# A change to a kernel

A Trainium2 kernel in raw Bass. Each change is traced through the code before it is run; then its result is given, and at the end why.

## The inputs

From the reference program:

~~~python
kernel_name = 'mk_gps_d1_gnn_r32_6e814c'
~~~

The reference program's inputs, by name, type and shape:

~~~text
x: float32 [3125, 256]
src: int32 [50000]
dst: int32 [50000]
L0_gnn_W: float32 [8, 256, 256]
L0_gnn_att_src: float32 [8, 256]
L0_gnn_att_dst: float32 [8, 256]
L0_gnn_bias_gat: float32 [8, 256]
L0_gnn_gate_weights: float32 [8]
L0_gnn_ln_gamma: float32 [256]
L0_gnn_ln_beta: float32 [256]
L0_gnn_Wo: float32 [256, 256]
L0_gnn_bo: float32 [256]
L0_mix_w_norm1: float32 [256]
L0_mix_w_qkv: float32 [256, 768]
L0_mix_w_out: float32 [256, 256]
L0_mix_b_out: float32 [256]
L0_mix_w_norm2: float32 [256]
L0_ffn_gate_w: float32 [256, 16]
L0_ffn_gate_b: float32 [16]
L0_ffn_w1: float32 [16, 256, 512]
L0_ffn_b1: float32 [16, 512]
L0_ffn_w2: float32 [16, 512, 256]
L0_ffn_b2: float32 [16, 256]
L0_ffn_gamma: float32 [256]
L0_ffn_beta: float32 [256]
~~~

## The kernel

This version passes the check below. Parts that the changes do not touch are left out, as marked.

~~~python
from contextlib import ExitStack
import concourse.bass as bass
from concourse import mybir
P = 128
N, D, H = 3125, 256, 8
KD = D // P
NT = -(-N // P)
NP = NT * P
LAST = N - (NT - 1) * P
NE = 50000
CHUNKS = -(-NE // P)
DW = P // H
# ... lines 13 to 26 left out
BIG = 1e30
QH = 8
HD = D // QH
E, F, FK = 16, 512, 512 // P
# ... lines 31 to 36 stand in the diff
I32, U32 = mybir.dt.int32, mybir.dt.uint32
ALU = mybir.AluOpType
ACT = mybir.ActivationFunctionType
AX = mybir.AxisListType
ds = bass.ds
class Count:
    def __init__(self, sem, n=1, base=0):
        self.sem, self.n, self.base = sem, n, base
    def at(self, t, k=None):
        return self.base + t * self.n + (self.n if k is None else k)
    def again(self, tiles):
        return Count(self.sem, self.n, self.at(tiles - 1))
    def then(self, tiles, n=1):
        return Count(self.sem, n, self.at(tiles - 1))
def wait(eng, count, t, k=None):
    v = count.at(t, k)
    if not isinstance(v, int) or v > 0:
        eng.wait_ge(count.sem, v)
def pipeline(eng, n, stages, U=2, extra=2, between=None):
    L = max(lag for lag, _ in stages)
    start = L + extra
    turns = (n - start) // U
    for tau in range(start):
        for lag, stage in stages:
            if 0 <= tau - lag < n:
                t = tau - lag
                stage(t, t % U, t // U)
    if between:
        between()
    with eng.Fori(0, turns) as i:
        for u in range(U):
            for lag, stage in stages:
                t = start + u - lag
                stage(i * U + t, t % U, i + t // U)
    for tau in range(start + turns * U, n + L):
        for lag, stage in stages:
            if 0 <= tau - lag < n:
                t = tau - lag
                stage(t, t % U, t // U)
def tile(T, t, lo, hi):
    return T[:, t, lo:hi] if isinstance(t, int) else T[:, ds(t, 1), lo:hi].rearrange("p t f -> p (t f)")
def col(T, t, n=1):
    return T[:, t * n:t * n + n] if isinstance(t, int) else T[:, ds(t * n, n)]
def row(T, t):
    return T[t * P:(t + 1) * P, :] if isinstance(t, int) else T[ds(t * P, P), :]
def at_row(ap):
    return bass.IndirectOffsetOnAxis(ap=ap, axis=0)
class Line:
    def __init__(self, sem):
        self.sem, self.n = sem, 0
    def on(self, eng):
        self.eng = eng
        return self
    def do(self, ins):
        ins.then_inc(self.sem, 1)
        self.n += 1
        self.eng.wait_ge(self.sem, self.n)
class Loads:
    def __init__(self, sem):
        self.sem, self.n = sem, 0
    def expect(self, n):
        self.n += n
    def wait(self, eng, but=0):
        eng.wait_ge(self.sem, 16 * (self.n - but))
def build(nc, a, out):
    with ExitStack() as top:
        def dram(name, shape, dt=F32):
            return nc.dram_tensor(name, shape, dt, kind="Internal").ap()
        def sb(name, shape, dt=F32, ctx=top):
            return ctx.enter_context(nc.sbuf_tensor(name, shape, dt))
        def ps(ctx, name, shape=(P, 512)):
            return ctx.enter_context(nc.psum_tensor(name, list(shape), F32))
        def sem(name):
            return top.enter_context(nc.semaphore(name))
# ... lines 111 to 117 stand in the diff
        o = 4 * P
        iota16, step_no = cst[:, o:o + 16], cst[:, o + 16:o + 16 + SJ]
        o += 16 + SJ
        tile_win, dst_no = cst[:, o:o + 2 * NT].rearrange("p (j t) -> p j t", t=NT), cst[:, o + 2 * NT:o + 2 * NT + 1]
# ... lines 122 to 124 left out
        from_end, part_row = cst[:, o:o + E], cst[:, o + E:o + 2 * E]
# ... lines 126 to 132 left out
        picks = sb("picks", [P, NT, REC])
# ... lines 134 to 136 left out
        y_all = both_y.rearrange("p (t f) -> p t f", f=D)
# ... lines 138 to 147 left out
        consts = Loads(sem("consts_loaded"))
        moves = Loads(sem("sp_moved"))
        s_gate = sem("s_gate")
# ... lines 151 to 160 left out
        with ExitStack() as ctx:
# ... lines 162 to 209 left out
            normed, copied, xT_ps, xT_sb = (Count(sem(n)) for n in ("normed", "copied", "xT_ps", "xT_sb"))
            qkv_ps, elu_e, v_sb = Count(sem("qkv_ps")), Count(sem("elu_e")), Count(sem("v_sb"), 2)
            qk_sb, a_sb, kv_done = Count(sem("qk_sb"), 2), Count(sem("a_sb"), 2), Count(sem("kv_done"))
            qT_ps, qT_sb = Count(sem("qT_ps")), Count(sem("qT_sb"))
            with nc.Block() as block:
                @block.sync
                def _(sp):
# ... lines 217 to 242 left out
                def _(pool):
                    pool.memset(xna[:, :, AS + H:RW], 0.0)
                    pool.memset(xna[:, :, ONE:ONE + 1], 1.0).then_inc(ones_in, 1)
                    pool.wait_ge(rows_ready, 1)
                    for j in range(SJ):
                        pool.indirect_dma_start(gsd[:, j, :], None, a["dst_chunk"][:, :], at_row(rowc[:, 0, j:j + 1])).then_inc(s_gsd, 16)
                    pool.wait_ge(s_gsd, 16 * SJ)
                    with nc.allow_non_contiguous_dma(reason="a word of each step"):
                        pool.dma_start(step_chunk[0, :].rearrange("(p j) -> p j", j=SJ), rowc[:, 0, :].bitcast(I32)).then_inc(s_chunk_row, 16)
                        pool.dma_start(step_chunk[1, :].rearrange("(p j) -> p j", j=SJ), gsd[:, :, P + 1]).then_inc(s_chunk_row, 16)
                    pool.wait_ge(s_chunk_row, 32)
                    pool.dma_start(chunk_row[:, :, :], step_chunk.rearrange("(o i) n -> o i n", o=1)).then_inc(s_chunk_row, 16)
                    pool.wait_ge(s_W, 32)
                    pool.wait_ge(s_att, 32)
                    for i in range(2):
                        pool.tensor_tensor(tmpW[:, 1 + i, :, :], W[:, 1, :, :], A[:, i, :, :], ALU.mult).then_inc(v_prod, 1)
                @block.scalar
                def _(act):
# ... lines 261 to 295 left out
                def _(pe):
# ... lines 297 to 325 left out
                    def kv(t, c, r):
                        wait(pe, qk_sb, t)
                        wait(pe, v_sb, t)
                        first, last = isinstance(t, int) and t == 0, isinstance(t, int) and t == NT - 1
# ... lines 330 to 345 left out
                def _(dve):
# ... lines 347 to 474 left out
        with ExitStack() as ctx:
# ... lines 476 to 489 left out
            after = sb("after", [P, P], ctx=ctx)
# ... lines 491 to 523 left out
            on = sb("on", [P, D], ctx=ctx)
# ... lines 525 to 557 left out
            with nc.Block() as block:
                @block.gpsimd
                def _(pool):
                    for j in range(SJ):
                        pool.indirect_dma_start(gad[:, j, :], None, ad_rows.rearrange("(w d) h -> w (d h)", d=DW), at_row(rowc[:, 1, j:j + 1])).then_inc(s_gad, 16)
                    def landed(k):
                        pool.wait_ge(s_rows[k % len(s_rows)], 16 * (k // len(s_rows) + 1))
                        pool.sem_inc(fetched, 1)
                    for k in range(CHUNKS):
                        if k >= len(s_rows):
                            landed(k - len(s_rows))
                        if k >= RING and k % FETCH == 0:
                            steps = pool.value_load(free_at[0:1, k // FETCH:k // FETCH + 1], min_val=1, max_val=GROUPS * G)
                            pool.wait_ge(prod.sem, steps)
                            pool.sem_inc(s_gate, 1)
                        pool.indirect_dma_start(rows[:, k % RING, :], None, node_rows[:, :], at_row(srcT[:, k:k + 1])).then_inc(s_rows[k % len(s_rows)], 16)
                    for k in range(CHUNKS - len(s_rows), CHUNKS):
                        landed(k)
                @block.vector
                def _(dve):
# ... lines 578 to 706 left out
                def _(act):
# ... lines 708 to 770 left out
                def _(pe):
# ... lines 772 to 863 left out
                def _(sp):
# ... lines 865 to 907 left out
                    sp.dma_start(md_rows.rearrange("(j p d) m -> p j (d m)", p=P, d=DW), mdT.rearrange("p j d i h -> p j (d i h)")).then_inc(moves.sem, 16)
                    moves.wait(sp)
# ... lines 910 to 913 left out
        with ExitStack() as ctx:
# ... lines 915 to 924 left out
            with nc.Block() as block:
                @block.sync
                def _(sp):
                    for k in range(KD):
                        sp.dma_start(W[:, k, :, :], a["W"][:, k * P:(k + 1) * P, :].rearrange("h p d -> p h d")).then_inc(moves.sem, 16)
                    moves.expect(KD)
                    sp.wait_ge(s_mdw, 32)
                    sp.dma_start(md_win.rearrange("(j p d) m -> p j (d m)", p=P, d=DW), mdw[:, :, :]).then_inc(moves.sem, 16)
                    moves.expect(1)
                    moves.wait(sp)
                    sp.dma_start(mdg[:, :, :, :], md_win[0:NP, :].rearrange("(t p) (i h) -> p t i h", p=P, h=H)).then_inc(moves.sem, 16)
                    moves.expect(1)
                @block.gpsimd
                def _(pool):
                    for j in range(2):
                        pool.indirect_dma_start(mdw[:, j, :], None, md_rows.rearrange("(s d) m -> s (d m)", d=DW), at_row(last_step[:, j:j + 1])).then_inc(s_mdw, 16)
                @block.scalar
                def _(act):
                    act.dma_start(wn2[:, :], a["mix_w_norm2"].partition_broadcast(P)).then_inc(consts.sem, 16)
                    for c in range(NT // HX):
                        act.dma_start(hxs[:, c * HX:(c + 1) * HX, :], mix_rows[c * HX * P:(c + 1) * HX * P, :].rearrange("(t p) f -> p t f", p=P)).then_inc(s_hx[c], 16)
                    act.activation(ms[:, :], ms[:, :], ACT.Sqrt, bias=eps[:, 1:2]).then_inc(rms_in, 1)
                    act.wait_ge(al_in, 1)
                    act.activation(es[:, 2:4, :, :], es[:, 2:4, :, :], ACT.Exp).then_inc(al_ex, 1)
                @block.vector
                def _(dve):
# ... lines 951 to 953 left out
                    consts.wait(dve)
# ... lines 955 to 961 left out
                    moves.wait(dve)
# ... lines 963 to 966 left out
                    dve.tensor_tensor(es[:, 3, :, :], es[:, 0, :, :], es[:, 1, :, :], ALU.subtract).then_inc(al_in, 1)
# ... lines 968 to 975 left out
        with ExitStack() as ctx:
# ... lines 977 to 986 left out
            tk = sb("tk", [P, 2, 2, E], ctx=ctx)
            last = sb("last_equal", [P, 2, 2], ctx=ctx)
            both = sb("both", [P, 2, E], ctx=ctx)
# ... lines 990 to 996 stand in the diff
            yt = sb("yt", [P, 2, D], ctx=ctx)
# ... lines 998 to 1004 stand in the diff
            nT_ps, nT_sb, g_ps, yT_ps, yT_sb = (Count(sem(n)) for n in ("nT_ps", "nT_sb", "g_ps", "yT_ps", "yT_sb"))
# ... lines 1006 to 1012 stand in the diff
            r_sum, r_mom, r_std, r_inv, r_out = r_norm = norm_counts("res")
            y_sum, y_mom, y_std, y_inv, y_out = y_norm = norm_counts("y")
            with nc.Block() as block:
                @block.sync
                def _(sp):
# ... lines 1018 to 1023 stand in the diff
                    def load_x(t, c, r):
                        wait(sp, x_sum, t - 2)
                        sp.dma_start(xt[:, c, :], row(a["x"], t)).then_inc(s_xt[c], 16)
                    pipeline(sp, NT, [(0, load_x), (8, store)])
                    for c in range(2):
                        sp.wait_ge(s_xo[c], 16 * len(range(c, NT, 2)))
                @block.gpsimd
                def _(pool):
                    def gather(t, c, r):
                        wait(pool, agg_in, t - 2)
                        pool.sem_inc(s_gate, 1)
                        pool.tensor_copy(lr[:, c:c + 1], col(last_row, t)).then_inc(lr_in.sem, 1)
                        wait(pool, lr_in, t)
                        pool.sem_inc(s_gate, 1)
                        pool.indirect_dma_start(AG[:, c, :, :].rearrange("p h f -> p (h f)"), None,
                                                agg_rows.rearrange("s (d h) f -> (s d) (h f)", h=H), at_row(lr[:, c:c + 1])).then_inc(s_AG[c], 16)
                    def with_bias(t, c, r):
                        wait(pool, r_sum, t - 2)
                        pool.tensor_tensor(xg[:, c, :], tile(xna, t, 0, D), gwb[:, :], ALU.add).then_inc(xg_in.sem, 1)
                    def with_x(t, c, r):
# ... lines 1044 to 1046 left out
                        pool.sem_inc(s_gate, 1)
                        pool.tensor_tensor(tile(x2, t, 0, D), tile(x2, t, 0, D), xt[:, c, :], ALU.add).then_inc(x_sum.sem, 1)
                    def with_beta(t, c, r):
                        if isinstance(t, int) and t == 0:
                            consts.wait(pool)
                        wait(pool, y_sum, t)
                        if not isinstance(r, int) or r > 0:
                            pool.wait_ge(s_xo[c], r * 16)
                        pool.tensor_tensor(xo[:, c, :], tile(x2, t, 0, D), betb[:, :], ALU.add).then_inc(xo_in.sem, 1)
                    def move_y(t, c, r):
                        wait(pool, y_kept, t)
# ... lines 1058 to 1070 stand in the diff
                @block.scalar
                def _(act):
                    def own_rows(t, c, r):
                        wait(act, agg_in, t - 2)
                        wait(act, aT_ps, t - 2)
                        act.sem_inc(s_gate, 1)
                        for h in range(H):
                            ins = act.activation(own[:, c, h, :], tile(xna, t, 0, D), ACT.Copy, scale=al[:, 1, t, h:h + 1] if isinstance(t, int) else al[:, 1, ds(t, 1), h:h + 1].rearrange("p t h -> p (t h)"))
# ... lines 1079 to 1084 left out
                    def root(i, counts):
                        def stage(t, c, r):
                            wait(act, counts[1], t)
                            act.activation(st[:, c, i, 7:8], st[:, c, i, 7:8], ACT.Sqrt, bias=eps[:, 0:1]).then_inc(counts[2].sem, 1)
                        return stage
                    def copy_n(t, c, r):
                        wait(act, nT_ps, t)
                        wait(act, g_ps, t - 2)
# ... lines 1093 to 1097 left out
                    def keep_y(t, c, r):
                        wait(act, y_out, t)
                        act.sem_inc(s_gate, 1)
                        act.activation(tile(y_all, t, 0, D), yt[:, c, :], ACT.Copy).then_inc(y_kept.sem, 1)
                    def keep_pick(t, c, r):
                        wait(act, placed, t)
                        act.sem_inc(s_gate, 1)
                        act.activation(tile(picks, t, 0, REC), pick[:, c, :], ACT.Copy).then_inc(pick_kept.sem, 1)
                    pipeline(act, NT, [(9, keep_pick), (4, root(0, r_norm)), (5, root(1, y_norm)), (2, copy_a), (4, copy_n), (5, keep_y), (5, copy_y), (0, own_rows)])
                @block.tensor
                def _(pe):
                    consts.wait(pe)
# ... lines 1110 to 1135 left out
                    def project(t, c, r):
# ... lines 1137 to 1140 left out
                        mm.then_inc(g_ps.sem, 1)
                    def turn_y(t, c, r):
                        wait(pe, y_out, t)
                        wait(pe, lg_in, t - 1)
                        wait(pe, placed, t - 3, 2)
# ... lines 1146 to 1148 left out
                    def rank(t, c, r):
                        wait(pe, picked, t)
                        wait(pe, lg_in, t + 1 if isinstance(t, int) and t == NT - 2 else t)
                        wait(pe, placed, t - 1, 2)
                        pe.matmul(pY[:, D + E:D + 2 * E], tri, both[:, c, :], start=True, stop=True)
                        pe.matmul(pY[:, D + 2 * E:D + 3 * E], ones, both[:, c, :], start=True, stop=True).then_inc(rank_ps.sem, 1)
# ... lines 1155 to 1161 left out
                def _(dve):
# ... lines 1163 to 1178 left out
                    def residual(t, c, r):
                        wait(dve, w_ps, t)
                        wait(dve, xg_in, t)
                        wait(dve, nT_ps, t - 2)
                        dve.tensor_tensor(res[:, c, :], pW[:, 0:D], xg[:, c, :], ALU.add).then_inc(r_sum.sem, 1)
                    def node_out(t, c, r):
                        wait(dve, x_sum, t)
                        wait(dve, g_ps, t)
                        dve.tensor_tensor(tile(x2, t, 0, D), pG[:, 0:D], tile(x2, t, 0, D), ALU.add).then_inc(y_sum.sem, 1)
                    source = lambda i, t, c: tile(x2, t, 0, D) if i else res[:, c, :]
                    def stats(i, counts):
                        def stage(t, c, r):
                            wait(dve, counts[0], t)
                            dve.sem_inc(s_gate, 1)
                            dve.bn_stats(st[:, c, i, 0:6], source(i, t, c)).then_inc(counts[1].sem, 1)
                        return stage
                    def moments(i, counts):
                        def stage(t, c, r):
                            wait(dve, counts[1], t, 1)
                            dve.sem_inc(s_gate, 1)
                            dve.bn_aggr(st[:, c, i, 6:8], st[:, c, i, 0:6]).then_inc(counts[1].sem, 1)
                        return stage
                    def inverse(i, counts):
# ... lines 1202 to 1205 left out
                    def normalise(i, counts):
                        def stage(t, c, r):
# ... lines 1208 to 1211 left out
                            dve.tensor_scalar(yt[:, c, :] if i else res[:, c, :], source(i, t, c), st[:, c, i, 6:7], st[:, c, i, 7:8],
                                              ALU.subtract, ALU.mult).then_inc(counts[4].sem, 1)
                        return stage
                    def logits(t, c, r):
                        wait(dve, lg_ps, t)
                        wait(dve, rank_ps, t - 2)
                        dve.tensor_tensor(lgt[:, c, 0, :], pY[:, D:D + E], gtb[:, :], ALU.add).then_inc(lg_in.sem, 1)
                    def top(i):
                        def stage(t, c, r):
# ... lines 1221 to 1223 left out
                            if i == 0:
                                wait(dve, lg_in, t)
                                wait(dve, pick_kept, t - 2)
                            wait(dve, picked, t, i)
# ... lines 1228 to 1237 left out
                            else:
                                wait(dve, rank_ps, t - 1)
                                ins = dve.tensor_tensor(both[:, c, :], one_hot(0), one_hot(1), ALU.add)
                            ins.then_inc(picked.sem, 1)
                        return stage
                    def place(i):
                        def stage(t, c, r):
                            wait(dve, placed, t, i)
                            if i == 0:
                                wait(dve, rank_ps, t)
                                wait(dve, placed, t - 1)
# ... lines 1249 to 1256 left out
                            else:
                                if not isinstance(r, int) or r > 0:
                                    dve.wait_ge(s_scat[c], r * 32)
                                ins = dve.tensor_scalar(slot_x[:, c, :], pick[:, c, 2 * E:2 * E + 2], 0.0, None, ALU.add)
                            ins.then_inc(placed.sem, 1)
                        return stage
                    v_chain.on(dve).do(dve.tensor_copy(used[:, :], part_row))
                    T, L = [(7, top(i)) for i in range(10)], [(8, place(i)) for i in range(5)]
                    pipeline(dve, NT, [(4, residual), (5, node_out), (4, stats(0, r_norm)), (6, logits), L[0], (5, stats(1, y_norm)), L[1], T[0],
                                       (4, moments(0, r_norm)), L[2], (5, moments(1, y_norm)), T[1], (1, neighbours(0, 1)), T[2], (1, neighbours(1, 2)), L[3],
                                       (4, inverse(0, r_norm)), T[3], (5, inverse(1, y_norm)), (1, neighbours(2, 3)), (4, normalise(0, r_norm)), T[4],
# ... lines 1268 to 1274 stand in the diff
        experts_ctx = ExitStack()
        w1 = sb("w1", [P, E, KD, F], ctx=experts_ctx)
        w2 = sb("w2", [P, E, FK, D], ctx=experts_ctx)
# ... lines 1278 to 1286 stand in the diff
            eng.dma_start(w1[:, e, :, :], a["ffn_w1"][e, :, :].rearrange("(k p) f -> p k f", p=P)).then_inc(s_w[e % WS], 16)
            eng.dma_start(w2[:, e, :, :], a["ffn_w2"][e, :, :].rearrange("(k p) f -> p k f", p=P)).then_inc(s_w[e % WS], 16)
        with ExitStack() as ctx:
            ti = sb("ti", [P, E], I32, ctx)
            tj = sb("tj", [1, 2, TILES, E], ctx=ctx)
# ... lines 1292 to 1304 stand in the diff
                    eng.dma_start(xs_rows[ds(first, P), :], zero[:, :]).then_inc(moves.sem, 16)
            with nc.Block() as block:
                @block.sync
                def _(sp):
                    sp.dma_start(jn[:, :], a["tile_no"][:, :]).then_inc(consts.sem, 16)
# ... lines 1310 to 1315 stand in the diff
                def _(act):
                    clear(act, 1)
                @block.vector
                def _(dve):
                    line = v_chain.on(dve)
                    line.do(dve.tensor_copy(free_row[:, :], used[0:1, :]))
                    dve.sem_inc(free_in, 1)
                    line.do(dve.tensor_tensor(te[:, 0, :], used[:, :], part_row, ALU.subtract))
                    line.do(dve.tensor_scalar(ti[:, :], te[:, 0, :], float(P - 1), None, ALU.add))
# ... lines 1325 to 1333 stand in the diff
                    line.do(dve.tensor_reduce(tv[:, 0:2, :], tj[:, :, :, :], AX.X, ALU.add))
                    line.do(dve.tensor_scalar(expert_of[:, :], tv[:, 0, :], float(E - 1), None, ALU.min))
# ... lines 1336 to 1350 stand in the diff
            ye = sb("ye", [P, 2, D], ctx=ctx)
            pX = [ps(ctx, f"pXe{c}") for c in range(2)]
            pH = [ps(ctx, f"pHe{c}") for c in range(2)]
            pY = [ps(ctx, f"pYe{c}") for c in range(2)]
            s_xe = [sem(f"s_xe{c}") for c in range(S3)]
# ... lines 1356 to 1362 stand in the diff
            def expert(eng, j):
                return eng.value_load(expert_of[0:1, j:j + 1] if isinstance(j, int) else expert_of[0:1, ds(j, 1)], min_val=0, max_val=E - 1)
            def of_expert(T, e, k):
                return T[:, ds(e, 1), k, :].rearrange("p e n -> p (e n)")
            with nc.Block() as block:
                @block.sync
                def _(sp):
                    for c in range(S3):
                        sp.wait_ge(s_xe[c], 16)
                    for e in range(E):
                        if e + 1 < E:
                            load_weights(sp, e + 1)
                        sp.wait_ge(s_w[e % WS], 32 * (e // WS + 1))
                        sp.sem_inc(w_ready, 1)
                @block.scalar
                def _(act):
                    act.wait_ge(m_in, 1)
# ... lines 1380 to 1386 stand in the diff
                        wait(act, he_ps, j)
                        wait(act, ye_ps, j - 2)
                        act.sem_inc(s_gate, 1)
                        for f in range(FK):
                            ins = act.activation(hT[:, c % 2, f, :], pH[c % 2][:, f * P:(f + 1) * P], ACT.Relu,
                                                 bias=b1[:, ds(e, 1), f:f + 1].rearrange("p e f -> p (e f)"))
                        ins.then_inc(he_sb.sem, 1)
                    pipeline(act, TILES, [(0, load), (2, relu)], U, S3)
                @block.tensor
                def _(pe):
                    def turn(j, c, r):
                        pe.wait_ge(s_xe[c % S3], (nth(c, r, S3) + 1) * 16)
# ... lines 1399 to 1401 left out
                        mm.then_inc(xeT_ps.sem, 1)
                    def hidden(j, c, r):
                        wait(pe, w1_in, j)
# ... lines 1405 to 1409 left out
                        mm.then_inc(he_ps.sem, 1)
                    def output(j, c, r):
# ... lines 1412 to 1414 left out
                        pe.sem_inc(s_gate, 1)
# ... lines 1416 to 1418 left out
                    pipeline(pe, TILES, [(1, hidden), (0, turn), (2, output)], U, S3)
                @block.vector
                def _(dve):
                    def copy_x(j, c, r):
# ... lines 1423 to 1433 stand in the diff
                    line.do(dve.reciprocal(wts[:, 0, :], m[:, 1, :]))
                    line.do(dve.tensor_tensor(wts[:, 1, :], wts[:, 0, :], m[:, 0, :], ALU.mult))
                    def take_w1(j, c, r):
                        e = expert(dve, j)
                        dve.wait_ge(w_ready, e + 1)
                        wait(dve, he_ps, j - S3)
                        dve.sem_inc(s_gate, 1)
                        dve.tensor_copy(w1e[:, c % S3, :, :], w1[:, ds(e, 1), :, :].rearrange("p e k f -> p (e k) f")).then_inc(w1_in.sem, 1)
                    def add_b2(j, c, r):
                        if isinstance(j, int) and j == 0:
                            dve.wait_ge(b2_in, 16)
                        e = expert(dve, j)
                        wait(dve, ye_ps, j)
                        if not isinstance(j, int) or j >= 2:
# ... lines 1448 to 1460 stand in the diff
        experts_ctx.close()
        with ExitStack() as ctx:
            U = 4
            g = sb("g", [P, U, 2, D], ctx=ctx)
            xb = sb("xb", [P, 2, D], ctx=ctx)
            v = sb("v", [P, U, D], ctx=ctx)
            o = sb("o", [P, 2, D], ctx=ctx)
            sf = sb("sf", [P, U, 8], ctx=ctx)
            gb = sb("gb", [P, D], ctx=ctx)
# ... lines 1470 to 1499 stand in the diff
                            dve.scalar_tensor_tensor(out=v[:, c, :], in0=g[:, c, k, :], scalar=w, in1=v[:, c, :] if k else tile(y_all, t, 0, D), op0=ALU.mult, op1=ALU.add).then_inc(v_in.sem, 1)
                        return stage
                    def stats(t, c, r):
                        wait(dve, v_in, t)
                        dve.sem_inc(s_gate, 1)
                        dve.bn_stats(sf[:, c, 0:6], v[:, c, :]).then_inc(v_mom.sem, 1)
                    def moments(t, c, r):
                        wait(dve, v_mom, t, 1)
                        dve.sem_inc(s_gate, 1)
                        dve.bn_aggr(sf[:, c, 6:8], sf[:, c, 0:6]).then_inc(v_mom.sem, 1)
# ... lines 1510 to 1526 stand in the diff
                    def load(t, c, r):
                        wait(sp, o_in, t - 2)
                        sp.dma_start(xb[:, c % 2, :], row(x2_rows, t)).then_inc(s_xb[c % 2], 16)
                    def store(t, c, r):
                        wait(sp, o_in, t)
                        sp.dma_start(row(out, t), o[:, c % 2, :]).then_inc(s_out[c % 2], 16)
                    pipeline(sp, NT, [(2, store), (0, load)], U, U)
                    for c in range(2):
                        sp.wait_ge(s_out[c], 16 * len(range(c, NT, 2)))
def constants():
# ... lines 1537 to 1542 left out
    parts = [np.eye(P), p[:, None] < p[None, :], np.ones((P, P)), same_window, np.tile(np.arange(16), (P, 1)),
             p[:, None] + P * np.arange(SJ)[None, :], window_in_tile, (p % DW)[:, None], same_step,
             np.tile(E - np.arange(E), (P, 1)), np.tile(PART * np.arange(E), (P, 1)),
             -np.eye(P), p[:, None] % H == p[None, :] % H, p[:, None] // H == np.arange(G)[None, :], (p // H + 1 + 2 * DW)[:, None]]
    return np.concatenate([np.asarray(x, np.float32) for x in parts], axis=1)
def lay_out(inputs):
# ... lines 1549 to 1555 left out
    a = {"x": x, "src_T": src.reshape(CHUNKS, P).T.astype(np.uint32), "dst_chunk": np.concatenate([np.concatenate([[DST_PAD], dst[P - 1:-1:P]]).astype(dst.dtype).reshape(-1, 1), dst.reshape(CHUNKS, P),
                                                     (np.arange(CHUNKS) % RING).astype(dst.dtype).reshape(-1, 1)], axis=1), "cst": constants(),
         "chunk_end": dst[P - 1::P][:CHUNKS - 1].reshape(1, -1), "chunk_no": np.arange(CHUNKS - 1, dtype=np.float32).reshape(1, -1)}
    for k, v in g.items():
        if k.startswith("L0_"):
            a[k.split("_", 2)[2] if k.split("_")[1] == "gnn" else k[3:]] = v
    for k in ("mix_w_norm1", "ln_gamma", "ln_beta"):
        a[k] = a[k].reshape(KD, P).T
# ... lines 1564 to 1569 stand in the diff
    from concourse.bass_utils import run_bass_kernel_spmd as _run
    nc = _bacc.Bacc("TRN2", target_bir_lowering=False, num_devices=1)
    arrays = lay_out(inputs)
    args = {k: nc.dram_tensor("in_" + k, v.shape, mybir.dt.from_np(v.dtype), kind="ExternalInput").ap()
            for k, v in arrays.items()}
    out = nc.dram_tensor("out", (NP, D), F32, kind="ExternalOutput").ap()
# ... lines 1576 to 1578 left out
~~~

## The check

Each version is built for the chip and then run in the instruction-level simulator with its race detector on. The run must end, and the outputs must be finite and agree with the reference within bounds. A version can fail by a data race, a semaphore race, a deadlock, NaN or inf, wrong values, a read of memory that it has not written, or a refusal by the build. The simulator fills memory that was never written with NaN and refuses most reads of bytes that still belong to an earlier tile.

## Change 1, to the kernel above

~~~diff
--- before.py
+++ after.py
@@ -31,6 +31,7 @@
 TILES = 2 * NP // P + E
 SLOTS = TILES * P
 PART = NP + P
+XW = D + 8
 REC = 2 * E + 4
 LN_EPS, RMS_EPS, ATT_EPS = 1e-5, 1e-6, 1e-6
 F32 = mybir.dt.float32
@@ -111,7 +112,7 @@
         node_rows = dram("node_rows", (NP, RW))
         ad_rows = dram("ad_rows", (NP, H))
         x2_rows = dram("x2_rows", (NP, D))
-        xs_rows, ys_rows = dram("xs_rows", (E * PART, D)), dram("ys_rows", (SLOTS, D))
+        xs_rows, home_rows = dram("xs_rows", (E * PART + P, XW)), dram("home_rows", (2 * NP, D))
         agg_rows = dram("agg_rows", (GROUPS * G, P, D))
         cst = sb("cst", [P, 4 * P + 16 + SJ + 2 * NT + 1 + HG * H + 2 * E + 2 * P + G + 1])
         ident, tri, ones, same_win = (cst[:, i * P:(i + 1) * P] for i in range(4))
@@ -990,7 +991,8 @@
             pick = sb("pick", [P, 2, REC], ctx=ctx)
             prod2 = sb("prod2", [P, 2, 2, E], ctx=ctx)
             slot_x = sb("slot_x", [P, 2, 2], U32, ctx)
-            ysc = sb("ysc", [P, 2, D], ctx=ctx)
+            ysc = sb("ysc", [P, 2, 2, XW], ctx=ctx)
+            home_no = sb("home_no", [P, NT, 2], ctx=ctx)
             res = sb("res", [P, 2, D], ctx=ctx)
             st = sb("st", [P, 2, 2, 8], ctx=ctx)
             nT = sb("nT", [P, 2, KD, P], ctx=ctx)
@@ -998,7 +1000,7 @@
             yT = sb("yT", [P, 2, KD, P], ctx=ctx)
             pA = [ps(ctx, f"pa{i}") for i in range(4)]
             pW, pG, pX, pY = ps(ctx, "pW_"), ps(ctx, "pG_"), ps(ctx, "pX_"), ps(ctx, "pY_")
-            consts.expect(3)
+            consts.expect(4)
             s_AG, s_xo = [sem(f"s_AG{c}") for c in range(2)], [sem(f"s_xo{c}") for c in range(2)]
             lr_in, own_in, agg_in, aT_ps = Count(sem("lr_in")), Count(sem("own_in")), Count(sem("agg_in")), Count(sem("aT_ps"), 4)
             aT_a, aT_v, w_ps = Count(sem("aT_a"), 2), Count(sem("aT_v"), 2), Count(sem("w_ps"))
@@ -1006,7 +1008,7 @@
             s_scat = [sem(f"s_scat{c}") for c in range(2)]
             xt = sb("xt", [P, 2, D], ctx=ctx)
             s_xt, x_sum = [sem(f"s_xt{c}") for c in range(2)], Count(sem("x_sum"), 2)
-            picked, rank_ps, placed, pick_kept, y_moved = Count(sem("picked"), 10), Count(sem("rank_ps")), Count(sem("placed"), 5), Count(sem("pick_kept")), Count(sem("y_moved"))
+            picked, rank_ps, placed, pick_kept, y_moved = Count(sem("picked"), 10), Count(sem("rank_ps")), Count(sem("placed"), 5), Count(sem("pick_kept")), Count(sem("y_moved"), 2, 1)
             lg_ps, lg_in, xg_in, xo_in, y_kept = (Count(sem(n)) for n in ("lg_ps", "lg_in", "xg_in", "xo_in", "y_kept"))
             def norm_counts(name):
                 return [Count(sem(name + "_sum")), Count(sem(name + "_mom"), 2), Count(sem(name + "_std")), Count(sem(name + "_inv")), Count(sem(name + "_out"))]
@@ -1018,6 +1020,7 @@
                     sp.dma_start(betb[:, :], a["ffn_beta"].partition_broadcast(P)).then_inc(consts.sem, 16)
                     sp.dma_start(gtw[:, :, :], a["ffn_gate_w"].rearrange("(k p) n -> p k n", p=P)).then_inc(consts.sem, 16)
                     sp.dma_start(gtb[:, :], a["ffn_gate_b"].partition_broadcast(P)).then_inc(consts.sem, 16)
+                    sp.dma_start(home_no[:, :, :], a["home_no"].rearrange("p (t k) -> p t k", k=2)).then_inc(consts.sem, 16)
                     def store(t, c, r):
                         wait(sp, xo_in, t)
                         sp.dma_start(row(x2_rows, t), xo[:, c, :]).then_inc(s_xo[c], 16)
@@ -1058,13 +1061,16 @@
                         if not isinstance(r, int) or r > 0:
                             pool.wait_ge(s_scat[c], r * 32)
                         pool.sem_inc(s_gate, 1)
-                        pool.tensor_copy(ysc[:, c, :], tile(y_all, t, 0, D)).then_inc(y_moved.sem, 1)
+                        pool.tensor_copy(ysc[:, c, :, 0:D], tile(y_all, t, 0, D).unsqueeze(1).to_broadcast([P, 2, D])).then_inc(y_moved.sem, 1)
+                        pool.tensor_copy(ysc[:, c, :, D:D + 1], (home_no[:, t, :] if isinstance(t, int) else home_no[:, ds(t, 1), :].rearrange("p t k -> p (t k)")).unsqueeze(2)).then_inc(y_moved.sem, 1)
                     def scatter(t, c, r):
                         wait(pool, placed, t)
                         wait(pool, y_moved, t)
                         pool.sem_inc(s_gate, 1)
                         for k in range(2):
-                            pool.indirect_dma_start(xs_rows[:, :], at_row(slot_x[:, c, k:k + 1]), ysc[:, c, :], None).then_inc(s_scat[c], 16)
+                            pool.indirect_dma_start(xs_rows[:, :], at_row(slot_x[:, c, k:k + 1]), ysc[:, c, k, :], None).then_inc(s_scat[c], 16)
+                    pool.memset(ysc[:, :, :, D:XW], 0.0).then_inc(y_moved.sem, 1)
+                    pool.wait_ge(y_moved.sem, 1)
                     pipeline(pool, NT, [(0, gather), (2, with_x), (3, with_bias), (6, with_beta), (7, move_y), (8, scatter)])
                     for c in range(2):
                         pool.wait_ge(s_scat[c], 32 * len(range(c, NT, 2)))
@@ -1268,7 +1274,6 @@
                                        (5, normalise(1, y_norm)), L[4], (2, copy_a), T[5], (1, neighbours(3, 4)), T[6], (1, neighbours(4, 5)), T[7],
                                        (1, neighbours(5, 6)), T[8], (1, neighbours(6, 7)), T[9], (1, neighbours(7, H))])
         node_ctx.close()
-        slot = sb("slot", [P, 2, NT], U32)
         wts = sb("wts", [P, 2, NT])
         expert_of = sb("expert_of", [1, TILES], I32)
         row_of = sb("row_of", [1, TILES], I32)
@@ -1278,9 +1283,7 @@
         b1 = sb("b1", [P, E, FK], ctx=experts_ctx)
         b2 = sb("b2", [P, E, D], ctx=experts_ctx)
         m = sb("m", [P, 2, NT], ctx=experts_ctx)
-        T = sb("T", [P, NT, 2, E], ctx=experts_ctx)
-        sy = sb("sy", [P, NT, 2], ctx=experts_ctx)
-        te = sb("te", [P, 3, E], ctx=experts_ctx)
+        te = sb("te", [P, 2, E], ctx=experts_ctx)
         WS = 2
         s_w = [sem(f"s_w{i}") for i in range(WS)]
         def load_weights(eng, e):
@@ -1292,13 +1295,13 @@
             tv = sb("tv", [1, 4, TILES], ctx=ctx)
             jn = sb("jn", [1, TILES], ctx=ctx)
             free_row = sb("free_row", [1, E], I32, ctx)
-            zero = sb("zero", [P, D], ctx=ctx)
+            zero = sb("zero", [P, XW], ctx=ctx)
             a_rt, m_in, free_in, zero_in = sem("a_rt"), sem("m_in"), sem("free_in"), sem("zero_in")
             consts.expect(2)
             b2_in = sem("b2_in")
-            moves.expect(E)
+            moves.expect(E + 1)
             def clear(eng, half):
-                eng.wait_ge(zero_in, 1)
+                eng.wait_ge(zero_in, 2)
                 eng.wait_ge(free_in, 1)
                 for e in range(half, E, 2):
                     first = eng.value_load(free_row[0:1, e:e + 1], min_val=0, max_val=E * PART - P)
@@ -1310,6 +1313,7 @@
                     sp.dma_start(b1[:, :, :], a["ffn_b1"][:, :, :]).then_inc(consts.sem, 16)
                     load_weights(sp, 0)
                     clear(sp, 0)
+                    sp.dma_start(xs_rows[E * PART:E * PART + P, :], zero[:, :]).then_inc(moves.sem, 16)
                     sp.dma_start(b2[:, :, :], a["ffn_b2"].partition_broadcast(P)).then_inc(b2_in, 16)
                     moves.wait(sp)
                 @block.scalar
@@ -1325,9 +1329,6 @@
                     line.do(dve.tensor_scalar(ti[:, :], ti[:, :], 7, None, ALU.arith_shift_right))
                     line.do(dve.tensor_copy(te[:, 0, :], ti[:, :]))
                     line.do(dve.tensor_tensor_scan(te[:, 1, :], ones[:, 0:E], te[:, 0, :], 0.0, ALU.mult, ALU.add))
-                    line.do(dve.tensor_tensor(te[:, 2, :], te[:, 1, :], te[:, 0, :], ALU.subtract))
-                    line.do(dve.tensor_scalar(te[:, 2, :], te[:, 2, :], float(P), None, ALU.mult))
-                    line.do(dve.tensor_tensor(te[:, 2, :], te[:, 2, :], part_row, ALU.subtract))
                     consts.wait(dve)
                     line.do(dve.tensor_tensor(tj[:, 0, :, :], te[0:1, 1, :].unsqueeze(1).to_broadcast([1, TILES, E]), jn[:, :].unsqueeze(2).to_broadcast([1, TILES, E]), ALU.is_le))
                     line.do(dve.tensor_tensor(tj[:, 1, :, :], tj[:, 0, :, :], te[0:1, 0, :].unsqueeze(1).to_broadcast([1, TILES, E]), ALU.mult))
@@ -1336,15 +1337,17 @@
                     line.do(dve.tensor_tensor(tv[:, 1, :], jn[:, :], tv[:, 1, :], ALU.subtract))
                     line.do(dve.tensor_scalar(tv[:, 2, :], tv[:, 0, :], float(E), float(P), ALU.is_lt, ALU.mult))
                     line.do(dve.tensor_tensor(tv[:, 1, :], tv[:, 1, :], tv[:, 2, :], ALU.mult))
-                    line.do(dve.tensor_scalar(tv[:, 3, :], tv[:, 0, :], float(E - 1), float(PART), ALU.min, ALU.mult))
+                    line.do(dve.tensor_scalar(tv[:, 3, :], tv[:, 0, :], float(E), float(PART), ALU.min, ALU.mult))
                     line.do(dve.tensor_tensor(row_of[:, :], tv[:, 1, :], tv[:, 3, :], ALU.add))
                 @block.gpsimd
                 def _(pool):
-                    pool.memset(zero[:, :], 0.0).then_inc(zero_in, 1)
+                    pool.memset(zero[:, 0:D], 0.0).then_inc(zero_in, 1)
+                    pool.memset(zero[:, D:XW], float(2 * NP)).then_inc(zero_in, 1)
         with ExitStack() as ctx:
             U = 6
             S3 = 3
-            xe = sb("xe", [P, S3, D], ctx=ctx)
+            xe = sb("xe", [P, S3, XW], ctx=ctx)
+            home = sb("home", [P, U], U32, ctx)
             xeT = sb("xeT", [P, 2, KD, P], ctx=ctx)
             w1e = sb("w1e", [P, S3, KD, F], ctx=ctx)
             hT = sb("hT", [P, 2, FK, P], ctx=ctx)
@@ -1356,7 +1359,7 @@
             s_ye = [sem(f"s_ye{c}") for c in range(2)]
             w_ready = sem("w_ready")
             xeT_ps, xeT_sb = xT_ps.again(NT), xT_sb.again(NT)
-            w1_in, he_ps = Count(sem("w1_in")), Count(sem("he_ps"))
+            w1_in, he_ps, home_in = Count(sem("w1_in")), Count(sem("he_ps")), xg_in.then(NT)
             he_sb, ye_ps, ye_sb = (Count(sem(n)) for n in ("he_sb", "ye_ps", "ye_sb"))
             def nth(c, r, slots):
                 return r * (U // slots) + c // slots
@@ -1380,7 +1383,8 @@
                     act.activation(m[:, 0, :], m[:, 0, :], ACT.Exp).then_inc(a_rt, 1)
                     def load(j, c, r):
                         wait(act, xeT_ps, j - S3)
-                        first = act.value_load(row_of[0:1, j:j + 1] if isinstance(j, int) else row_of[0:1, ds(j, 1)], min_val=0, max_val=E * PART - P)
+                        wait(act, home_in, j - S3)
+                        first = act.value_load(row_of[0:1, j:j + 1] if isinstance(j, int) else row_of[0:1, ds(j, 1)], min_val=0, max_val=E * PART)
                         act.dma_start(xe[:, c % S3, :], xs_rows[ds(first, P), :]).then_inc(s_xe[c % S3], 16)
                     def relu(j, c, r):
                         e = expert(act, j)
@@ -1423,11 +1427,10 @@
                         wait(dve, xeT_ps, j)
                         wait(dve, he_ps, j - 2)
                         dve.tensor_copy(xeT[:, c % 2, :, :], pX[c % 2][:, 0:D].rearrange("p (k f) -> p k f", k=KD)).then_inc(xeT_sb.sem, 1)
+                    def take_home(j, c, r):
+                        wait(dve, xeT_ps, j)
+                        dve.tensor_copy(home[:, c:c + 1], xe[:, c % S3, D:D + 1]).then_inc(home_in.sem, 1)
                     line = v_chain.on(dve)
-                    line.do(dve.tensor_tensor(T[:, :, :, :], picks[:, :, 0:2 * E].rearrange("p t (k e) -> p t k e", k=2),
-                                              te[:, 2, :].unsqueeze(1).unsqueeze(1).to_broadcast([P, NT, 2, E]), ALU.mult))
-                    line.do(dve.tensor_reduce(sy[:, :, :], T[:, :, :, :], AX.X, ALU.add))
-                    line.do(dve.tensor_tensor(slot[:, :, :].rearrange("p k t -> p t k"), sy[:, :, :], picks[:, :, 2 * E:2 * E + 2], ALU.add))
                     dve.tensor_tensor(m[:, 0, :], picks[:, :, 2 * E + 3], picks[:, :, 2 * E + 2], ALU.subtract).then_inc(m_in, 1)
                     dve.wait_ge(a_rt, 1)
                     line.do(dve.tensor_scalar(m[:, 1, :], m[:, 0, :], 1.0, None, ALU.add))
@@ -1448,13 +1451,14 @@
                             dve.wait_ge(s_ye[c % 2], nth(c, r, 2) * 16)
                         dve.sem_inc(s_gate, 1)
                         dve.tensor_tensor(ye[:, c % 2, :], pY[c % 2][:, 0:D], b2[:, ds(e, 1), :].rearrange("p e n -> p (e n)"), ALU.add).then_inc(ye_sb.sem, 1)
-                    pipeline(dve, TILES, [(1, copy_x), (0, take_w1), (3, add_b2)], U, S3)
+                    pipeline(dve, TILES, [(1, copy_x), (0, take_w1), (1, take_home), (3, add_b2)], U, S3)
                 @block.gpsimd
                 def _(pool):
                     def store(j, c, r):
+                        wait(pool, home_in, j)
                         wait(pool, ye_sb, j)
                         pool.sem_inc(s_gate, 1)
-                        pool.dma_start(row(ys_rows, j), ye[:, c % 2, :]).then_inc(s_ye[c % 2], 16)
+                        pool.indirect_dma_start(home_rows[:, :], at_row(home[:, c:c + 1]), ye[:, c % 2, :], None, bounds_check=2 * NP - 1, oob_is_err=False).then_inc(s_ye[c % 2], 16)
                     pipeline(pool, TILES, [(0, store)], U, S3)
                     for c in range(2):
                         pool.wait_ge(s_ye[c], 16 * (TILES // 2))
@@ -1470,30 +1474,48 @@
             s_g = [sem(f"s_g{c}") for c in range(U)]
             consts.expect(1)
             s_xb, s_out = [sem(f"s_xb{c}") for c in range(2)], [sem(f"s_out{c}") for c in range(2)]
-            v_in, v_mom, v_sd, v_inv = Count(sem("v_in"), 2), y_mom.again(NT), y_std.again(NT), y_inv.again(NT)
-            o_in = Count(sem("o_fin"), 2)
+            v_in, v_mom, v_sd, v_inv = Count(sem("v_in"), 2), y_mom.again(NT), y_std.again(NT), y_inv.then(NT, 2)
+            o_in = Count(sem("o_fin"), 3)
             def nth(c, r):
                 return r * (U // 2) + c // 2
             with nc.Block() as block:
-                @block.gpsimd
-                def _(pool):
-                    for t in range(NT):
-                        wait(pool, v_in, t - U)
-                        for k in range(2):
-                            pool.indirect_dma_start(g[:, t % U, k, :], None, ys_rows[:, :], at_row(slot[:, k, t:t + 1])).then_inc(s_g[t % U], 16)
                 @block.scalar
                 def _(act):
                     def std(t, c, r):
                         wait(act, v_mom, t)
                         act.activation(sf[:, c, 7:8], sf[:, c, 7:8], ACT.Sqrt, bias=eps[:, 0:1]).then_inc(v_sd.sem, 1)
-                    pipeline(act, NT, [(0, std)], U, U)
+                    def load_pair(t, c, r):
+                        wait(act, v_in, t - U)
+                        first = 2 * t * P
+                        pair = home_rows[first:first + 2 * P, :] if isinstance(t, int) else home_rows[ds(first, 2 * P), :]
+                        act.dma_start(g[:, c, :, :], pair.rearrange("(p k) f -> p k f", k=2)).then_inc(s_g[c], 16)
+                    def normed(t, c, r):
+                        if not isinstance(t, int) or t >= 2:
+                            act.wait_ge(s_out[c % 2], nth(c, r) * 16)
+                        act.sem_inc(s_gate, 1)
+                        wait(act, v_inv, t)
+                        act.sem_inc(s_gate, 1)
+                        act.activation(o[:, c % 2, :], v[:, c, :], ACT.Identity, scale=sf[:, c, 7:8], bias=sf[:, c, 6:7]).then_inc(o_in.sem, 1)
+                    pipeline(act, NT, [(0, load_pair), (2, std), (3, normed)], U, U)
+                @block.gpsimd
+                def _(pool):
+                    consts.wait(pool)
+                    def scaled(t, c, r):
+                        wait(pool, o_in, t, 1)
+                        pool.sem_inc(s_gate, 1)
+                        pool.tensor_tensor(o[:, c % 2, :], o[:, c % 2, :], gb[:, :], ALU.mult).then_inc(o_in.sem, 1)
+                    def finish(t, c, r):
+                        wait(pool, o_in, t, 2)
+                        pool.sem_inc(s_gate, 1)
+                        pool.wait_ge(s_xb[c % 2], (nth(c, r) + 1) * 16)
+                        pool.tensor_tensor(o[:, c % 2, :], o[:, c % 2, :], xb[:, c % 2, :], ALU.add).then_inc(o_in.sem, 1)
+                    pipeline(pool, NT, [(0, scaled), (0, finish)], U, U)
                 @block.vector
                 def _(dve):
-                    consts.wait(dve)
                     def add_expert(k):
                         def stage(t, c, r):
                             if k == 0:
-                                dve.wait_ge(s_g[c], (r + 1) * 32)
+                                dve.wait_ge(s_g[c], (r + 1) * 16)
                             else:
                                 wait(dve, v_in, t, 1)
                             w = wts[:, k, t:t + 1] if isinstance(t, int) else wts[:, k, ds(t, 1)]
@@ -1510,17 +1532,11 @@
                     def inverse(t, c, r):
                         wait(dve, v_sd, t)
                         dve.reciprocal(sf[:, c, 7:8], sf[:, c, 7:8]).then_inc(v_inv.sem, 1)
-                    def scaled(t, c, r):
-                        if not isinstance(t, int) or t >= 2:
-                            dve.wait_ge(s_out[c % 2], nth(c, r) * 16)
-                        wait(dve, v_mom, t)
-                        dve.scalar_tensor_tensor(out=o[:, c % 2, :], in0=v[:, c, :], scalar=sf[:, c, 6:7], in1=gb[:, :], op0=ALU.subtract, op1=ALU.mult).then_inc(o_in.sem, 1)
-                    def finish(t, c, r):
-                        wait(dve, o_in, t, 1)
-                        wait(dve, v_inv, t)
-                        dve.wait_ge(s_xb[c % 2], (nth(c, r) + 1) * 16)
-                        dve.scalar_tensor_tensor(out=o[:, c % 2, :], in0=o[:, c % 2, :], scalar=sf[:, c, 7:8], in1=xb[:, c % 2, :], op0=ALU.mult, op1=ALU.add).then_inc(o_in.sem, 1)
-                    pipeline(dve, NT, [(0, add_expert(0)), (1, inverse), (1, scaled), (0, add_expert(1)), (1, finish), (0, stats), (0, moments)], U, U)
+                    def shift(t, c, r):
+                        wait(dve, v_inv, t, 1)
+                        dve.sem_inc(s_gate, 1)
+                        dve.scalar_tensor_tensor(out=sf[:, c, 6:7], in0=sf[:, c, 6:7], scalar=-1.0, in1=sf[:, c, 7:8], op0=ALU.mult, op1=ALU.mult).then_inc(v_inv.sem, 1)
+                    pipeline(dve, NT, [(0, add_expert(0)), (1, inverse), (0, add_expert(1)), (1, shift), (0, stats), (0, moments)], U, U)
                 @block.sync
                 def _(sp):
                     sp.dma_start(gb[:, :], a["ffn_gamma"].partition_broadcast(P)).then_inc(consts.sem, 16)
@@ -1564,6 +1580,7 @@
     a["ffn_b1"] = a["ffn_b1"].reshape(E, FK, P).transpose(2, 0, 1)
     a["tile_no"] = np.arange(TILES, dtype=np.float32).reshape(1, -1)
     a["WoT"] = a.pop("Wo").T
+    a["home_no"] = (2 * (np.arange(NT)[None, :, None] * P + np.arange(P)[:, None, None]) + np.arange(2)).reshape(P, 2 * NT).astype(np.float32)
     return {k: np.ascontiguousarray(v) for k, v in a.items()}
 def kernel(**inputs):
     import concourse.bacc as _bacc
~~~

### Trace

1. The hunks in order.
 - XW = 264 is added. xs_rows becomes (16·PART+128, 264). ys_rows is replaced by home_rows (2·NP, 256).
 - ysc becomes [P,2,2,264], and home_no [P,25,2] is new, with its load on consts (expect 4).
 - y_moved becomes Count(n=2, base=1). move_y makes two copies, scatter takes ysc[:,c,k,:], and a memset precedes the pool pipeline.
 - slot, T and sy go, and te shrinks to 2 rows. zero becomes 264 wide, zero_in is waited to 2, and moves.expect is E+1.
 - row_of is capped at expert E. xe becomes 264 wide, and home [P,6] U32 with home_in = xg_in.then(NT) is new.
 - take_home is added, and the expert store becomes an indirect scatter with a bounds check.
 - The final phase moves loads and normalisation to scalar, scale and add to gpsimd, and shift to vector.
 - The home_no host array is added.

2. Sizes. N=3125, so NT=25, NP=3200, PART=3328, TILES=6400/128+16=66 and SLOTS=8448. xs_rows has 16·3328+128=53376 rows. home_no on the host is 2(128t+p)+k, reshaped to (128,50): numpy broadcasting gives (P,NT,2). The maximum is 6399, exact in fp32. The padding marker is 2·NP=6400, above bounds 6399.

3. y_moved. The memset of columns 256..263 increments to 1, and pool waits for 1 before the pipeline. `at(t)` is 1+2t+2, so tile 0 waits for 3 and tile 24 for 51. Both copies are from pool, which also issues the scatter. Does an earlier user count in y_moved with base 0? Besides the memset and its wait, only move_y and scatter show it. Could the value 3 be met by the wrong increments? Increments come from one engine, and the next move_y for t+1 is issued after scatter(t)? Lags are 7 and 8: at tau, move_y(tau-7) is issued before scatter(tau-8). Scatter(t) then waits for 1+2t+2 while move_y(t+1) has also been issued, so increments of tile t+1 lie beside it. On the pool's FIFO the completions are in order per core, and an instruction counts when all eight cores finish; the earlier form had the same shape with one increment per tile. Each core finishes t's share before t+1's, so t+1's completion cannot precede t's.

4. ysc reuse. move_y(t) waits s_scat[c] for r·32 when r>0. With U=2, c=t%2 and r=t//2, so t=2 waits 32: both scatters of tile 0, issued at tau 8, before move_y(2) at tau 9. Data bytes 0:D and column D are written, and columns D+1.. come from the memset. The whole row of 264 is scattered and finite.

5. home_no load. consts.wait(pool) stands in with_beta at t=0, lag 6, with the expectation of 4 included in the Python total when that code is built. It is issued before move_y(0) at tau 7. Is consts.n final then? `consts.expect(4)` runs before the block. The listed sp loads include betb, gtw, gtb and home_no: three earlier plus one, so four. Pool reads home_no after that wait. The broadcast copy has output [P,2,256] and input [P,1→2,256]. In dynamic form `tile` gives a rearranged 2D AP, then unsqueeze(1) and a broadcast. The home copy is [P,2,1] against home_no[:,t,:].unsqueeze(2), also [P,2,1].

6. Scatter target. `xs_rows[:, :]` rows are 264 wide and the source is ysc[:,c,k,:], 264 wide. slot_x stays pick+part row, below E·PART.

7. zero and clear. Pool memsets 0:D and D:XW, two increments, and clear waits for 2. Clear writes rows first..first+127 per expert after its used rows, so padding rows carry 6400. Each expert's used count is at most 3200 and PART allows 128 more, so it fits. Does clear follow the scatters? Pool waits on s_scat at the earlier block's end. The extra write at E·PART comes from sp after clear(sp,0), which already waited zero_in. Moves expect 17: eight by sp, eight by act, one extra. moves.wait(sp) covers all.

8. row_of. For unused tiles, tv0 counts is_le over cumulative tiles and reaches 16. tv1 is multiplied by 0 for unused tiles, and tv3 = 16·3328=53248, the dummy row block. Its 128 rows end at 53376. value_load max is E·PART, matching. Precision: 53248 is exact. The weights for unused tiles use expert 15, finite on zeros. A tile of 128 rows of a used expert reads first+jP; past the used count but within the cleared 128. Good.

9. te. Former te[:,2,:] users were slot computations, both removed. slot's readers are removed with the gather block. T and sy have no other printed user. `ones` in the scan is the cst slice.

10. take_home(j,c,r): waits xeT_ps at j, then copies xe[:,c%3,256:257] fp32 to U32 home[:,c]. Is xe loaded then? xeT_ps(j) is incremented by PE's turn, after s_xe wait of that tile. PE's matmul completion implies the load landed; vector waits for it transitively. xe slot reuse: load(j) waits xeT_ps j-3 and home_in j-3, so the copy is finished. PE's `turn` must read columns 0:D only; its body is left out, but it indexed per k in width P. Load j=3 at act tau 3 waits home_in(0), produced by vector at tau 1. No vector wait there depends on load 3: copy_x(0), take_w1(1). take_w1(1) waits w_ready and, for j≥3, he_ps j-3.

11. home reuse. home has 6 columns, c=j%6. take_home(j) writes column c while scatter(j-6) must have read its offsets. The vector order at tau: copy_x(tau-1), take_w1(tau), take_home(tau-1), add_b2(tau-3). Before take_home(j), add_b2(j-3) ran at the previous trip (tau=j, index j-3). add_b2(j-3) waits s_ye[c%2] for nth(c,r,2)·16, that is stores of tiles of the same parity below j-3: j-5, j-7 and so on. The opposite parity comes from add_b2(j-4), which waits for store j-6. So store j-6 has landed before take_home(j). Vector passes the waits in queue order, so the ordering holds. Check j=6: add_b2(2) waits s_ye[0]≥16, store 0. It is issued at tau 5, before take_home(6) at tau 7.

12. home_in = xg_in.then(NT): base xg_in.at(24)=25, n=1, so take_home(0) gives 26. xg_in was incremented by pool in the earlier block, now by vector; blocks separate them. Does another name re-use xg_in afterwards? None shows. Pool waits 26+j. Act waits j-3 likewise: for j=0, value at(-3)=25-3+1=23>0, already met by 25. xeT_ps.again behaves so already. With static j=2, 25 is met.

13. Store: wait home_in, ye_sb, then the indirect scatter of ye[:,c%2,:] with U32 offsets; 6400 exceeds 6399 and is dropped. Real ids are unique, so all 6400 rows of home_rows are written once, provided every token, padded ones included, is scattered. Are the 75 padding tokens of tile 24 routed? Their picks come from finite padded rows; `scatter` covers all 128 partitions for 25 tiles, so each of 3200×2 entries has a home, and TILES assumes 2·NP. Dropped descriptors still must deliver the 16 increments; the Trainium skill does not say so of dropped rows, but of a DMA issued from gpsimd it says that all 16 engines post the +1, whatever the transfer shape. s_ye final waits 16·33 per parity hold.

14. Final phase load_pair: home_rows[256t:256t+256] viewed (p k) f → p k f; row 2(128t+p)+k. It matches home_no. g's [P,2,256] slice receives it. s_g now gets 16 per tile and the wait is (r+1)·16. Reuse: v_in at t-4, both adds done. Pool's s_ye waits end the previous block, so home_rows has landed.

15. Scalar pipeline: (0 load_pair),(2 std),(3 normed), U=4, extra 4, start=7, turns=(25-7)//4=4. Vector: L=1, start=5, turns 5. load_pair(t) waits v_in(t-4). At act tau: load(tau), std(tau-2), normed(tau-3). Vector at tau: add0(tau), inverse(tau-1), add1(tau), shift(tau-1), stats, moments(tau). inverse(t) needs std(t), at act tau t+2, which is behind load_pair(t+2), needing v_in(t-2): done. normed(t-1) at act tau t+2 comes after std(t). std(t) also lies behind normed(t-2), at tau t+1, which needs inv(t-2) and s_out of t-4. No cycle appears: store(t-4) needs finish(t-4), which needs normed(t-4) and xb load. sp order at tau: store(tau-2), load(tau); load(t) waits o_in(t-2), the same as store. Thus load(t) follows store(t-2) and precedes store(t-1): finish(t) needs load(t), and that needs only o_in(t-2).

16. o_in semaphore with n=3. normed(t) increments from act, scaled and finish from pool. scaled waits 3t+1, finish 3t+2, store 3t+3. Could normed(t+1) run before scaled(t) and satisfy counts falsely? normed(t+1) uses o slot (t+1)%2 and waits s_out of store(t-1) and v_inv, so it is free to run while scaled(t) is pending. Then o_in holds 3t (through finish t-1), +1 from normed(t), +1 from normed(t+1)=3t+2 before scaled(t) increments. finish(t)'s wait for 3t+2 then is met by normed(t+1) instead of scaled(t). Does something prevent this?

17. The only waits in normed(t+1) are s_out and v_inv. s_out[(t+1)%2] for the store of t-1; v_inv(t+1) from shift(t+1). Neither depends on scaled(t): vector waits v_sd, v_in and s_g only, with load_pair tied to v_in. At t=0, normed(0) and normed(1) have no s_out wait at all, so o_in=2 is reachable with scaled(0) still running. finish(0) waits for 2 and may pass before scaled(0) has completed. Likewise store(t) waits 3t+3: normed(t), normed(t+1), scaled(t) make 3 with finish(t) incomplete, so a store could read an unfinished o.

18. Does pool order save finish? Same pool engine, same partitions, so on the chip, per core, it follows in order, yet the store from sp is not protected: store(0) waits 3 and increments possible are normed(0), normed(1), scaled(0). This is a wait that different increments can meet. For a middle trip, store(10) at 33 meets base 30 plus normed(10), normed(11), scaled(10). normed(11) needs store(9), which needs 30; it does not need finish(10).

19. v_inv = y_inv.then(NT,2): inverse and shift are both on vector. inverse(t+1) is issued after shift(t), which waited for inverse(t), so shift(t) at 25+2t+1 is clean. normed's wait is 25+2t+2: shift(t) precedes inverse(t+1) in FIFO. sf column 6 and 7 are read by normed(t), and moments(t+4) rewrites them: stats(t+4) needs v_in(t+4), after load_pair(t+4) on act, behind normed(t) at tau t+3. Only issue order; add0(t+4) overwriting v while normed(t) reads it is separated by normed(t) having been issued before the load is, though ScalarE completion is not proved by issue of a DMA. That is a second, narrower suspicion.

20. Forecast. Scatter widening, the padding marker and home rows close by counts. The fault met is o_in: act's normed(t+1) and pool's scaled/finish(t) increments mix without order, so waits at 3t+2 and 3t+3 can be met by differing increments. Vector runs ahead freely, so the overlap is ordinary. The race detector should report a semaphore race, ahead of the data race on o.

Verdict before the run: it fails with a semaphore race (chance of passing: 10 in 100).

### Result

The version failed with a semaphore race.

~~~text
SemaphoreRace: Activation (I-30713) increments semaphore 255:o_fin from 3 to 4 and is not ordered after Pool (I-30911)'s wait for it >= 2, which can be met by Pool (I-30909) (incremented it to 2) and also by this update: on hardware the wait may pass after either.
~~~

## Trying a fix

Steps 16 to 18 found this. The Pool wait for >= 2 is `finish(0)`; Pool I-30909 is `scaled(0)`. Activation I-30713, most likely `normed(1)`, raises the same `o_fin` unordered after that wait. ScalarE needs its own count. Step 19's reuse of `v` and `sf` needs a wait too.

~~~diff
--- before.py
+++ after.py
@@ -1476,5 +1476,5 @@
             s_xb, s_out = [sem(f"s_xb{c}") for c in range(2)], [sem(f"s_out{c}") for c in range(2)]
             v_in, v_mom, v_sd, v_inv = Count(sem("v_in"), 2), y_mom.again(NT), y_std.again(NT), y_inv.then(NT, 2)
-            o_in = Count(sem("o_fin"), 3)
+            o_in, o_norm = Count(sem("o_fin"), 2), y_out.again(NT)
             def nth(c, r):
                 return r * (U // 2) + c // 2
@@ -1496,5 +1496,5 @@
                         wait(act, v_inv, t)
                         act.sem_inc(s_gate, 1)
-                        act.activation(o[:, c % 2, :], v[:, c, :], ACT.Identity, scale=sf[:, c, 7:8], bias=sf[:, c, 6:7]).then_inc(o_in.sem, 1)
+                        act.activation(o[:, c % 2, :], v[:, c, :], ACT.Identity, scale=sf[:, c, 7:8], bias=sf[:, c, 6:7]).then_inc(o_norm.sem, 1)
                     pipeline(act, NT, [(0, load_pair), (2, std), (3, normed)], U, U)
                 @block.gpsimd
@@ -1502,9 +1502,9 @@
                     consts.wait(pool)
                     def scaled(t, c, r):
-                        wait(pool, o_in, t, 1)
+                        wait(pool, o_norm, t)
                         pool.sem_inc(s_gate, 1)
                         pool.tensor_tensor(o[:, c % 2, :], o[:, c % 2, :], gb[:, :], ALU.mult).then_inc(o_in.sem, 1)
                     def finish(t, c, r):
-                        wait(pool, o_in, t, 2)
+                        wait(pool, o_in, t, 1)
                         pool.sem_inc(s_gate, 1)
                         pool.wait_ge(s_xb[c % 2], (nth(c, r) + 1) * 16)
@@ -1517,4 +1517,5 @@
                             if k == 0:
                                 dve.wait_ge(s_g[c], (r + 1) * 16)
+                                wait(dve, o_norm, t - U)
                             else:
                                 wait(dve, v_in, t, 1)
~~~

Now only pool raises `o_fin`, to 2t+1 and 2t+2, and only ScalarE raises `o_norm`, which starts at 25 on the semaphore of `y_out`, so none is added beyond number 255. The new vector wait needs `normed(t-4)`, whose `shift(t-4)` was issued three trips earlier, so no cycle forms. The remaining risks are a left-out user of `y_out` and a second fault in the expert phase. Chance of passing: 77 in 100.

The patched version passed the check.

The run confirms the counts: with `o_fin` raised by pool alone and ScalarE counting on `y_out`'s semaphore, no race is left in the simulator (not run on a chip). The patch cures the fault. "Step 19's reuse of `v` and `sf` needs a wait too" is false: `inverse(t-2)` already ordered `normed(t-4)` before `add_expert(0)` of t. That extra wait was never tested alone. No overlap and no part of the change is given up.

## Why change 1 failed

An increment that a wait for at least a count did not count is safe when it is ordered after the wait or after the increments that the wait counted. The reported ScalarE increment of `o_fin` is ordered after neither, since `normed(1)` waits for nothing that `scaled(0)` or `finish(0)` does. In the passing kernel `scaled` and `finish` both ran on vector, the one incrementer of `o_fin`.

By the code a chip is harmed (not run): `normed(0)`, `normed(1)` and `scaled(0)` make 3, which lets `store(0)` send `o`, and `load(2)` overwrite `xb`, before `finish(0)` ends.

The trace in hindsight. The forecast was right, by the real cause. Steps 16 and 17 decided it, and step 18 carried it to the store at 3.

Step 17 is false in "vector waits v_sd, v_in and s_g only": `moments` also waits `v_mom` and `shift` waits `v_inv`. Both are vector's own increments in this block, so the conclusion stands.

Step 10 rested on the left-out body of `turn`, and step 13 assumed that dropped rows still give the 16 increments; the patched version passed with both unchanged, which settles them for the simulator only.

Step 19 is false in "Only issue order": vector passes `inverse(t+2)` before `add_expert(0)` of t+4, and its `v_sd` wait needs `std(t+2)`, which ScalarE runs after `normed(t)` in its in-order queue. The failing run did not report that doubt.

To carry over. When a stage of a chain that shares one counting semaphore moves to another engine, check for each wait on that semaphore whether the next tile's increment from that engine is ordered after the wait or after the increments that the wait counts. If it is ordered after neither, order it so or give that engine its own semaphore.
